# A change to a kernel

A Trainium2 kernel in raw Bass. Each change is traced through the code before it is run; then its result is given, and at the end why.

## The inputs

From the reference program:

~~~python
kernel_name = 'mk_recurrent_d2_jaxref_r8_2f9d27'
~~~

The reference program's inputs, by name, type and shape:

~~~text
L0_attn_x: float32 [2, 1024, 128]
L0_attn_W_dq: float32 [64, 128]
L0_attn_W_uq: float32 [128, 64]
L0_attn_W_dkv: float32 [64, 128]
L0_attn_W_uk: float32 [128, 64]
L0_attn_W_uv: float32 [128, 64]
L0_attn_W_o: float32 [128, 128]
L0_ffn_w_gate: float32 [352, 128]
L0_ffn_w_up: float32 [352, 128]
L0_ffn_w_down: float32 [128, 352]
L1_attn_Wq: float32 [6, 128, 128]
L1_attn_bq: float32 [6, 128]
L1_attn_Wk: float32 [6, 128, 128]
L1_attn_bk: float32 [6, 128]
L1_attn_Wv: float32 [6, 128, 128]
L1_attn_bv: float32 [6, 128]
L1_attn_Wo: float32 [6, 128, 128]
L1_attn_bo: float32 [6, 128]
L1_attn_g1: float32 [6, 128]
L1_attn_be1: float32 [6, 128]
L1_attn_W1: float32 [6, 128, 512]
L1_attn_b1: float32 [6, 512]
L1_attn_W2: float32 [6, 512, 128]
L1_attn_b2: float32 [6, 128]
L1_attn_g2: float32 [6, 128]
L1_attn_be2: float32 [6, 128]
L1_attn_gf: float32 [128]
L1_attn_bf: float32 [128]
L1_ffn_gate_w: float32 [128, 32]
L1_ffn_shared_gate_w: float32 [128, 256]
L1_ffn_shared_up_w: float32 [128, 256]
L1_ffn_shared_down_w: float32 [256, 128]
L1_ffn_routed_gate_w: float32 [32, 128, 256]
L1_ffn_routed_up_w: float32 [32, 128, 256]
L1_ffn_routed_down_w: float32 [32, 256, 128]
~~~

## The kernel

This version passes the check below. Parts that the changes do not touch are left out, as marked.

~~~python
from contextlib import ExitStack
import concourse.bass as bass
from concourse import mybir
F32 = mybir.dt.float32
BF16 = mybir.dt.bfloat16
U32 = mybir.dt.uint32
I32 = mybir.dt.int32
ALU = mybir.AluOpType
ACT = mybir.ActivationFunctionType
X = mybir.AxisListType.X
P = 128
B, T, C = 2, 1024, 128
# ... lines 13 to 36 left out
def pool_constants(pool, g):
    zeroed = 0
    for t, value in ((g.ident, 0.0), (g.minus_half, -0.5), (g.ones16, 1.0), (g.mask_tok, 0.0), (g.mask_key, 0.0), (g.zeros, 0.0),
# ... lines 40 to 43 left out
    pool.affine_select(out=g.ident, in_=g.ident, compare_op=ALU.not_equal, fill=1.0, base=0,
# ... lines 45 to 63 left out
def dve_masks(dve, g):
    dve.wait_ge(g.s_const, 8)
    dve.tensor_copy(g.ident16, g.ident).then_inc(g.s_mask, 1)
    dve.tensor_copy(g.mask_tok16, g.mask_tok).then_inc(g.s_mask, 1)
    dve.tensor_copy(g.mask_key16, g.mask_key).then_inc(g.s_mask, 1)
    dve.tensor_copy(g.block_mask.rearrange("p (h m) -> p h m", m=D),
                    g.head_mask.unsqueeze(2).to_broadcast([P, H, D])).then_inc(g.s_mask, 1)
    dve.tensor_reduce(g.var_mask, g.head_mask.rearrange("p (r v) -> p v r", v=VAR), X, ALU.max).then_inc(g.s_mask, 1)
    dve.wait_ge(g.s_mask, 5)
    dve.tensor_copy(g.quad_mask.rearrange("p (v m) -> p v m", m=D),
                    g.var_mask.unsqueeze(2).to_broadcast([P, VAR, D])).then_inc(g.s_mask, 1)
# ... lines 75 to 100 left out
def attention_and_ffn(nc, g, new_sem, x, a, f):
# ... lines 102 to 112 left out
    PIECES = sorted([(at, "w", n) for n, at in enumerate(W_AT)] + [(at, "x", n) for n, at in enumerate(X_AT)])
# ... lines 114 to 165 left out
    out_normed = new_sem("out_normed")
# ... lines 167 to 219 left out
    with ExitStack() as ctx:
# ... lines 221 to 234 left out
        p2 = [ps(f"p2_{i}", [P, 512]) for i in range(2)]
        po = ps("po", [P, 512])
        ptr = ps("ptr", [P, 4, 4, 32])
# ... lines 238 to 258 left out
        pw = [p1[0][:, 0, :], p1[0][:, 1, :], ptr[:, :, :, :].rearrange("p a b c -> p (a b c)")]
        pp = [p1[1][:, 0, :], p1[1][:, 1, :], p1[0][:, 0, :], p1[0][:, 1, :]]
        pt = [p2[0], p2[1]]
        pv = [po[:, :].rearrange("p (n c) -> p n c", c=C), ptr[:, :, :, :].rearrange("p a b c -> p a (b c)")]
# ... lines 263 to 274 left out
        def pe_weights(pe):
            pe.wait_ge(g.s_const, 1)
            pe.wait_ge(w_loaded, 16 * 6)
            for s, (out, lhs, rhs) in enumerate(steps):
# ... lines 279 to 283 left out
                if rhs is None:
                    pe.transpose(o, lhs[:, :], g.ident).then_inc(w_pe, 1)
                else:
                    pe.matmul(o, lhs[:, :], rhs[:, :], start=True, stop=True).then_inc(w_pe, 1)
        def pe_turn_x(pe, b):
# ... lines 289 to 291 left out
            for k in range(4):
                last = pe.transpose(pt[b % 2][:, P * k:P * k + P], g.xn[:, 4 * b + k, :], g.ident)
# ... lines 294 to 406 left out
        def score_bank(i, n):
            if last(i) and n % 4 >= 2:
                return p1[1][:, n % 4 - 2, :]
            return p2[n % 2]
        def pe_turn_xq(pe, n):
            buf = bank_free(pe, ("xt", 0, n))
            pe.wait_ge(q_done, 1 + PIECES.index((X_AT[n], "x", n)))
            for k in range(2):
                last = pe.transpose(buf[:, 0, P * k:P * k + P], g.xn[:, 2 * n + k, :], g.ident)
            last.then_inc(xt_turned, 1)
        def pe_turn_w(pe, n):
            buf = bank_free(pe, ("wt", 0, n))
            pe.wait_ge(q_done, 1 + PIECES.index((W_AT[(2, 3, 5)[n]], "w", (2, 3, 5)[n])))
            if n < 2:
                for k in range(5 * n, (5, 8)[n]):
                    at = WROWS * (k - 5 * n)
                    last = pe.transpose(buf[:, 0, at:at + WROWS], w_gu[:, C * k:C * k + C], g.ident[0:WROWS, 0:WROWS])
            else:
                for c, (lo, w) in enumerate(CHUNKS):
                    last = pe.transpose(buf[0:w, 0, P * c:P * c + P], w_dn[:, lo:lo + w], g.ident)
# ... lines 427 to 434 left out
        def pe_turn_h(pe, t):
            buf = bank_free(pe, ("turn", 0, t))
            pe.wait_ge(h_quant, t + 1)
            for c, (lo, w) in enumerate(CHUNKS):
                last = pe.transpose(buf[0:w, 0, P * c:P * c + P], hid_q[:, t % 2, lo:lo + w], g.ident)
# ... lines 440 to 447 left out
        def pe_params(pe):
            buf = bank_free(pe, ("params", 0, 0))
            pe.wait_ge(g.params_cols_in, 16 * 7)
            pe.transpose(buf[:, 0, 0:10 * LAYERS], g.by_row, g.ident[0:10 * LAYERS, 0:10 * LAYERS]).then_inc(params_turned, 1)
        def pe_units(pe, G, sub):
            for kind, i, n in units_at(G, sub):
                if kind == "max":
                    pe_unit(pe, i, n)
                if kind == "top0":
                    pe_max_half(pe, n)
                if kind == "top":
                    pe_max(pe, i)
                if kind == "wt":
                    pe_turn_w(pe, n)
                if kind == "xt":
                    pe_turn_xq(pe, n)
                if kind == "up":
                    pe_up(pe, n)
                if kind == "turn":
                    pe_turn_h(pe, n)
                if kind == "down":
                    pe_down(pe, n)
                if kind == "params":
                    pe_params(pe)
        def pe_unread(pe, bank, n):
            for _ in range(n):
                pe.matmul(bank, g.ident16, g.ident16.unsqueeze(1).to_broadcast([P, 4, P]), start=True, stop=True)
        def pe_unit(pe, i, u):
            qt, heads = UNITS[u]
            pe_unread(pe, ptr[:, :, :, :].rearrange("p k r m -> p k (r m)"), UNREAD.get((i, u), 0))
            buf = bank_free(pe, ("max", i, u))
            if u == 0:
                after(pe, packed, i, PACKED, 0)
            keys = (qt + 1) * P
            for n, h in enumerate(heads):
                for lo in range(0, keys, 512):
                    w = min(512, keys - lo)
                    bank = n + lo // 512
                    diag = lo + w == keys
                    last = pe.matmul(buf[:, bank, 0:w], q_at(i, h, qt * P, P, KROWS), k_at(i, h, lo, w, KROWS),
                                     start=True, stop=not diag)
                    if diag:
                        last = pe.matmul(buf[:, bank, w - P:w], g.ident16, g.mask_tok16, start=False, stop=True)
            last.then_inc(sc1_ready, 1)
        def pe_max_half(pe, f):
            pe_unread(pe, ptr[:, :, :, :].rearrange("p k r m -> p k (r m)"), 5)
            buf = bank_free(pe, ("top0", 0, f))
            pe.wait_ge(sc1_reduced, (LOW, NU)[f])
            pe.transpose(buf[0:16, 0, 0:P], rowmax[:, f, :, :].rearrange("p r t -> p (r t)"), g.ident).then_inc(max0_turned, 1)
        def pe_max(pe, i):
            buf = bank_free(pe, ("top", i, 0))
            after(pe, sc1_reduced, i, NU, NU)
            pe.transpose(buf[0:32, 0, 0:P], rowmax[:, :, :, :].rearrange("p f r t -> p (f r t)"), g.ident).then_inc(max_turned, 1)
        def pe_scores(pe, i, s, r):
            q, kt = STEPS[s]
            j = max(0, kt - 4 * q)
            n = 4 * s + r
            if not last(i) or n < 2:
                after(pe, exp_done, i, 4 * NS, n - 1)
            elif n < 4:
                released(pe, LAST_USER[1])
            else:
                after(pe, exp_done, i, 4 * NS, n - 3)
            bank = score_bank(i, n)
            done = pe.matmul(bank[:, P * j:512], k_at(i, r, kt * P, P), q_at(i, r, 512 * q + P * j, 512 - P * j),
                             start=True, stop=kt < 4 * q)
            if kt >= 4 * q:
                done = pe.matmul(bank[:, P * j:P * j + P], g.ident16, g.mask_key16, start=False, stop=True)
            done.then_inc(sc2_ready, 1)
        def pe_values(pe, i, s):
            q, kt = STEPS[s]
            j = max(0, kt - 4 * q)
            if s == 0:
                after(pe, v_staged, i, 1, 5)
            if kt == 0:
                after(pe, out_kept, i, 2, q)
            for r in range(4):
                after(pe, exp_done, i, 4 * NS, 4 * s + r + 1)
                last = pe.matmul(po[32 * r:32 * r + 32, P * j:512], v_now[i % 2][:, r, kt, :], probs[:, 4 * (s % 2) + r, P * j:512],
                                 start=kt == 0, stop=kt == 4 * q + 3)
            last.then_inc(pv_done, 1)
        def pe_turn(pe, i, q):
            after(pe, out_kept, i, 2, q + 1)
            after(pe, out_normed, i, 2, q)
            for k in range(4):
# ... lines 533 to 538 stand in the diff
                pe_units(pe, NS * i + s, -1)
                if first(i) and s in (0, 4):
                    pe.wait_ge(max0_row, (16, 32)[s // 4])
                pe_scores(pe, i, s, 0)
                pe_scores(pe, i, s, 1)
                pe_units(pe, NS * i + s, 0)
                if s > 0:
                    pe_values(pe, i, s - 1)
                if s == 4 and not first(i):
                    pe_turn(pe, i - 1, 1)
                if s == 8:
                    pe_turn(pe, i, 0)
                pe_scores(pe, i, s, 2)
                pe_units(pe, NS * i + s, 1)
                pe_scores(pe, i, s, 3)
                pe_units(pe, NS * i + s, 2)
            pe_values(pe, i, NS - 1)
        def act_units(act, G):
            for kind, _, n in units_at(G, 0):
                if kind == "xt":
                    act.wait_ge(xt_turned, n + 1)
                    act.activation(x_qt[:, XQ * n:XQ * n + XQ], bank_of(("xt", 0, n))[:, 0, 0:XQ], ACT.Copy).then_inc(x_staged, 1)
                if kind == "wt":
                    buf = bank_of(("wt", 0, n))
                    act.wait_ge(wt_turned, n + 1)
                    if n < 2:
                        lo, hi = (0, 5 * WROWS, 8 * WROWS)[n:n + 2]
                        act.activation(wt_gu[:, lo:hi], buf[:, 0, 0:hi - lo], ACT.Copy).then_inc(wt_kept, 1)
                    else:
                        act.activation(wt_dn[:, 0:2, :].rearrange("p c n -> p (c n)"), buf[:, 0, 0:2 * P], ACT.Copy)
                        act.activation(wt_dn[0:96, 2, :], buf[0:96, 0, 2 * P:3 * P], ACT.Copy).then_inc(wt_kept, 1)
                if kind == "up":
                    act.wait_ge(gu_ready, n + 1)
                    if n >= 2:
                        act.wait_ge(h_made, n - 1)
                    act.activation(silu[:, n % 2, :], bank_of(("up", 0, n))[:, 0, 0:FF], ACT.Silu).then_inc(silu_done, 1)
                if kind == "turn":
                    buf = bank_of(("turn", 0, n))
                    act.wait_ge(h_turned, n + 1)
                    if n >= 2:
                        act.wait_ge(y_ready, n - 1)
                    act.activation(hid_t[:, n % 2, 0:2, :].rearrange("p c n -> p (c n)"), buf[:, 0, 0:2 * P], ACT.Copy).then_inc(h_kept, 1)
                    act.activation(hid_t[0:96, n % 2, 2, :], buf[0:96, 0, 2 * P:3 * P], ACT.Copy).then_inc(h_kept, 1)
                if kind == "down":
                    act.wait_ge(y_ready, n + 1)
                    act.activation(g.gate[:, C * n:C * n + C], bank_of(("down", 0, n))[:, 0, 0:C], ACT.Copy).then_inc(y_kept, 1)
                if kind == "params":
                    pt_cols = bank_of(("params", 0, 0))[:, 0, 0:10 * LAYERS]
                    act.wait_ge(params_turned, 1)
                    act.activation(g.cols, pt_cols, ACT.Copy)
                    act.activation(g.cols_neg, pt_cols[:, 0:2 * LAYERS], ACT.Copy, scale=-1.0)
                    act.activation(g.cols_up, pt_cols[:, 0:2 * LAYERS], ACT.Identity, bias=g.ones[:, 0:1]).then_inc(params_kept, 1)
            if G in UP_AT[1:]:
                act_silu(act, UP_AT.index(G) - 1)
        def act_silu(act, b):
            here = g.gate[:, 4 * C * b:4 * C * b + 4 * C]
            act.wait_ge(y_kept, 4 * b + 4)
            act.activation(here, here, ACT.Silu).then_inc(y_silu, 1)
        def act_item(act, i):
            for s, (q, kt) in enumerate(STEPS):
                j = max(0, kt - 4 * q)
                for r in range(4):
                    n = 4 * s + r
                    after(act, sc2_ready, i, 4 * NS, n + 1)
                    if r == 0:
                        after(act, pv_done, i, NS, s - 1)
                    act.activation(probs[:, 4 * (s % 2) + r, P * j:512], score_bank(i, n)[:, P * j:512], ACT.Exp).then_inc(exp_done, 1)
                    if r == 1:
                        act_units(act, NS * i + s)
                if s == 0 and not first(i):
                    act_keep(act, i - 1, 1)
                if s == 4:
                    act_keep(act, i, 0)
        def act_keep(act, i, q):
            after(act, pv_done, i, NS, 4 if q == 0 else NS)
            after(act, out_turned, i, 2, q)
            act.activation(out_t[:, :], po[:, :], ACT.Copy).then_inc(out_kept, 1)
        def dve_unit(dve, i, u):
            qt, heads = UNITS[u]
            h, n, keys = heads[0], len(heads), (qt + 1) * P
# ... lines 619 to 659 left out
        def dve_norm(dve, i, q):
            after(dve, out_turned, i, 2, q + 1)
            if q == 1:
                after(dve, out_normed, i, 2, 1)
            else:
                after(dve, out_normed, i, 2, 0)
            dve.reciprocal(rden[:, :, :], ptr[:, :, :, D]).then_inc(out_link, 1)
            after(dve, out_link, i, 2, q + 1)
            for k in range(4):
                last = dve.tensor_tensor(g.attn[:, (i * TB + 4 * q + k) * 32:(i * TB + 4 * q + k + 1) * 32].rearrange("p (r m) -> p r m", m=D),
                                         ptr[:, k, :, 0:D], rden[:, k, :].unsqueeze(2).to_broadcast([P, 4, D]), ALU.mult)
            last.then_inc(out_normed, 1)
# ... lines 672 to 685 left out
        def dve_piece_scale(dve, p):
            _, kind, n = PIECES[p]
# ... lines 688 to 698 left out
        def pool_piece_norm(pool, p):
            _, kind, n = PIECES[p]
# ... lines 701 to 703 left out
            pool.tensor_tensor(three(xq_work[0:rows, 0:width]), three(here),
                               xq_inv[0:rows, 0:width // FB].unsqueeze(2).to_broadcast([rows, width // FB, FB]), ALU.mult).then_inc(q_normed, 1)
        def dve_piece_round(dve, p):
            _, kind, n = PIECES[p]
# ... lines 708 to 715 left out
        def pool_piece_dequant(pool, p):
            _, kind, n = PIECES[p]
# ... lines 718 to 720 left out
            pool.tensor_tensor(three(here), three(xq_work[0:rows, 0:width]),
                               xq_scale[0:rows, 0:width // FB].unsqueeze(2).to_broadcast([rows, width // FB, FB]), ALU.mult).then_inc(q_done, 1)
        def spread(t, n):
            return t[:, n % 2, :].unsqueeze(2).to_broadcast([P, FF // FB, FB])
# ... lines 725 to 755 left out
        def dve_sum(dve, b):
# ... lines 757 to 761 left out
            after(dve, out_normed, 4 * seq + 3, 2, half + 1)
# ... lines 763 to 777 left out
        def dve_quantise(dve, G, half):
            for p, (at, _, _) in enumerate(PIECES):
# ... lines 780 to 811 left out
        def pool_item(pool, i):
            for s in range(NS):
# ... lines 814 to 816 left out
                for p, (at, _, _) in enumerate(PIECES):
# ... lines 818 to 826 left out
                if G - 1 in SUM_AT:
                    pool_rstd1(pool, SUM_AT.index(G - 1))
        def max_to_pack(sp, i, f, done):
            dst = g.qpack[KROWS:SROWS, i % PACK_RING * 4 * T:(i % PACK_RING + 1) * 4 * T]
            sp.dma_start(dst.rearrange("p (r f n) -> p r f n", r=4, f=2)[:, :, f, :],
                         g.max_dram[2 * i + f].rearrange("p (r t) q -> p r (t q)", r=4)).then_inc(done, 16)
        def sp_max_half(sp, f):
            sp.wait_ge(max0_split, f + 1)
            sp.dma_start(g.max_dram[f].rearrange("p n q -> n p q"), max_part[0:16, :, :]).then_inc(max0_stored, 16)
            sp.wait_ge(max0_stored, 16 * f + 16)
            max_to_pack(sp, 0, f, max0_row)
        def sp_max(sp, i):
            after(sp, max_split, i - 1, 1, 1)
            for f in range(2):
                sp.dma_start(g.max_dram[2 * i + f].rearrange("p n q -> n p q"), max_part[16 * f:16 * f + 16, :, :]).then_inc(max_stored, 16)
            after(sp, max_stored, i - 1, 32, 32)
            for f in range(2):
                max_to_pack(sp, i, f, max_row)
        def pool_stage(pool, i):
            after(pool, pv_done, i, NS, -NS)
            pool.tensor_copy(v_now[i % 2][:, :, :, 0:D].rearrange("p r t m -> p (r t) m"),
                             g.v_aug[:, i * 4 * TB * D:(i + 1) * 4 * TB * D].rearrange("p (a m) -> p a m", m=D)).then_inc(v_staged, 1)
        with nc.Block() as block:
            @block.sync
            def _(sp):
                for b in range(4):
                    sp.dma_start(g.x[:, 4 * b:4 * b + 4, :], x[:, 4 * b:4 * b + 4, :]).then_inc(x_in[b], 16)
                sp.dma_start(w_gu[:, 0:4 * C].rearrange("p (g k) -> p g k", k=C), f.w_gate.rearrange("(g p) k -> p g k", p=WROWS)).then_inc(fw_in, 16)
                sp.dma_start(w_gu[:, 4 * C:8 * C].rearrange("p (g k) -> p g k", k=C), f.w_up.rearrange("(g p) k -> p g k", p=WROWS)).then_inc(fw_in, 16)
                sp.dma_start(w_dn[:, :], f.w_down).then_inc(fw_in, 16)
                sp.wait_ge(g.s_zero, 3)
                sp.dma_start(g.kpack[KROWS:SROWS, :].rearrange("p (r n) -> p r n", n=512),
                             g.ones16.unsqueeze(1).to_broadcast([3, PACK_RING * 4 * T // 512, 512])).then_inc(ones_in, 16)
                sp_stores(sp, 0)
                sp.wait_ge(stored[0], 16 * 6)
                pack(sp, g, 0, packed_first, range(0, 6))
                sp_stores(sp, 1)
                pack(sp, g, 1, packed, range(0, 3))
                sp_max_half(sp, 0)
                pack(sp, g, 1, packed, range(3, 9))
                sp_max_half(sp, 1)
                for i in range(ITEMS):
                    if not first(i):
                        sp_max(sp, i)
                    if i + 2 < ITEMS:
                        if i + 2 == 4:
                            sp.wait_ge(stored[1], 16 * 6)
                        sp.wait_ge(packed, PACKED * (i + 1))
                        after(sp, sc2_ready, i, 4 * NS, (3 - PACK_RING) * 4 * NS)
                        pack(sp, g, i + 2, packed)
                    if i == 2:
                        load_transformer_params(sp, g, f.next)
                    if i == 3:
                        clear_slots(sp, g)
                sp.wait_ge(max0_row, 32)
                sp.wait_ge(max_row, 32 * (ITEMS - 1))
            @block.tensor
            def _(pe):
                pe_weights(pe)
                pe.wait_ge(w_kept, len(steps))
                pe_turn_x(pe, 0)
                pe_turn_x(pe, 1)
                pe_project(pe, 0)
                pe_project(pe, 1)
                pe_turn_x(pe, 2)
                pe_turn_x(pe, 3)
                pe_project(pe, 2)
                pe_project(pe, 3)
                pe.wait_ge(g.s_mask, 3)
                pe_unread(pe, p2[0][:, :].rearrange("p (k n) -> p k n", n=P), 18)
                pe.wait_ge(rest1, 8)
                pe.wait_ge(vkept, NQ)
                pe.wait_ge(packed_first, PACKED - 16 * 6)
                pe.wait_ge(packed_pool, 16 * 6)
                for u in range(LOW):
                    pe_unit(pe, 0, u)
                pe_max_half(pe, 0)
                for u in range(LOW, REST[0][0]):
                    pe_unit(pe, 0, u)
                pe.wait_ge(ones_in, 16)
# ... lines 907 to 912 stand in the diff
                    act.dma_start(t[:, :], src).then_inc(w_loaded, 16)
                act_weights(act)
                act_turned_x(act, 0)
                act_turned_x(act, 1)
                act_parts(act, 0)
                act_values(act, 0)
                act_values(act, 1)
                act_turned_x(act, 2)
                act_turned_x(act, 3)
                act_parts(act, 1)
                act.wait_ge(stored[0], 16 * 6)
                act_values(act, 2)
                act_values(act, 3)
                act.wait_ge(stored[1], 16 * 6)
                for i in range(ITEMS):
                    act_item(act, i)
                act_keep(act, ITEMS - 1, 1)
                act_silu(act, 3)
            @block.vector
            def _(dve):
                dve_stats(dve, 0)
                dve_stats(dve, 1)
                dve_normed(dve, 0)
                dve_normed(dve, 1)
                dve_stats(dve, 2)
                dve_stats(dve, 3)
                dve_parts(dve, 0)
                dve_normed(dve, 2)
                dve_normed(dve, 3)
                dve_parts(dve, 1)
                dve_masks(dve, g)
                for u in range(LOW):
                    dve_unit(dve, 0, u)
                dve_max_half(dve, 0)
                for u in range(LOW, REST[0][0]):
                    dve_unit(dve, 0, u)
                for i in range(ITEMS):
                    dve_item(dve, i)
                dve_norm(dve, ITEMS - 1, 1)
                dve_sum(dve, 3)
                dve_sum_normed(dve, 3)
            @block.gpsimd
            def _(pool):
                pool_constants(pool, g)
                for b in range(4):
                    pool_rstd0(pool, b)
                pool_masks(pool, g)
                for v in v_now:
                    pool.memset(v[:, :, :, D:D + 1], 1.0).then_inc(v_staged, 1)
                    pool.memset(v[:, :, :, D + 1:], 0.0).then_inc(v_staged, 1)
                pool.wait_ge(ones_in, 16)
                pool.wait_ge(stored[0], 16 * 6)
                pack(pool, g, 0, packed_pool, range(6, 9))
                pool.wait_ge(vkept, NQ)
                pool_stage(pool, 0)
                for i in range(ITEMS):
                    pool_item(pool, i)
                pool.memset(g.eps, ATT_EPS)
                pool.wait_ge(g.params_rows_in, 16 * 9)
                pool.tensor_tensor(g.rows[:, 3, :], g.rows[:, 3, :], g.b2_rows, ALU.add)
                pool_rstd1(pool, 3)
LAYERS = 6
DFF = 512
CH = 64
NCH = 512 // CH
ATT_EPS = 1e-6
VAR = 4
DVE_VARS, ACT_VARS, POOL_VARS = [0, 1], [2], [3]
G1, BE1, G2, BE2 = (LAYERS * n for n in range(2, 6))
B1 = LAYERS * 6
def transformer_and_mixture(nc, g, new_sem, a):
    s = Shared()
    s.flip_ready = new_sem("lt_flip_ready")
    s.flip_kept = new_sem("lt_flip_kept")
    s.flip_turned = new_sem("lt_flip_turned")
    s.x_ready = new_sem("lt_x_ready")
    s.xt_ready = new_sem("lt_xt_ready")
    s.wa_in = new_sem("lt_wa_in")
    s.wb1_in = new_sem("lt_wb1_in")
    s.wb2_in = new_sem("lt_wb2_in")
# ... lines 993 to 1039 left out
    s.xb_done = new_sem("lt_xb_done")
# ... lines 1041 to 1092 left out
    with ExitStack() as ctx:
# ... lines 1094 to 1147 left out
        pj = [ps("pj0"), ps("pj1")]
        pa = ps("pa", (P, 2, 512))
        pn, pst = ps("pn"), ps("pst")
        pb = [ps("pb0"), ps("pb1")]
        p_gu, p_x, p_d = pj, [pa[:, 0, :], pa[:, 1, :]], [pn, pst]
        def pe_project_q(pe, l, k):
# ... lines 1154 to 1158 left out
            pe.matmul(pj[0][:, :], wq[:, :], x_t[:, k, :], start=True, stop=True).then_inc(s.proj_q, 1)
        def pe_project_k(pe, l, k):
            t = l * 4 + k
            after(pe, s.ln_done, t, 1, 0)
            pe.matmul(pj[1][:, :], wk[:, :], x_t[:, k, :], start=True, stop=True).then_inc(s.proj_k, 1)
        def pe_values(pe, l, k):
            t = l * 4 + k
            after(pe, s.q_done, t, 1, 1)
            for ch in range(NCH):
                for par in range(2):
                    last = pe.matmul(pj[0][64 * par:64 * par + 64, CH * ch:CH * ch + CH], x_t[:, k, CH * ch:CH * ch + CH],
                                     wv[:, :].rearrange("c (q a m) -> c q a m", a=2, m=D)[:, :, par, :], start=True, stop=True)
            last.then_inc(s.v_proj, 1)
        def pe_keys(pe, l, k):
# ... lines 1173 to 1176 left out
            for half in range(2):
                for c in range(4):
                    ch = 4 * half + c
                    last = pe.transpose(pj[half][0:64, P * c:P * c + P], k_t[k % 2][:, CH * ch:CH * ch + CH], g.ident)
                last.then_inc(s.kd_turned, 1)
        def pe_den(pe, l, k):
# ... lines 1183 to 1185 left out
            pe.matmul(pj[1][:, :], g.block_mask, qk_c[:, :], start=True, stop=True).then_inc(s.den_ready, 1)
# ... lines 1187 to 1222 left out
        def pe_update(pe, l, k, ch):
            t = l * 4 + k
            if ch == 0:
                after(pe, s.kd_kept, t, 2, 2)
                after(pe, s.st_kept, t, NCH, 0)
                if HALF(k) == 1:
                    for r in range(4):
                        rows_ = slice(32 * r, 32 * r + 32)
                        pe.matmul(pst[rows_, 0:32], g.ident[rows_, rows_], carry[rows_, SEQ(k), :], start=True, stop=False, skip_group_check=True)
            else:
                after(pe, s.st_kept, t, NCH, ch)
            for r in range(4):
                v = v_st[k % 2][:, ch, r, :, :]
                v = bass.AP(v.tensor, v.offset, [v.ap[0], [32 + 2 * D, 2], [1, 2 * D]])
                last = pe.matmul(pst[32 * r:32 * r + 32, 0:32].rearrange("p (w m) -> p w m", w=2), k_d[k % 2][:, ch, 32 * r:32 * r + 32], v,
                                 start=ch == 0 and HALF(k) == 0, stop=True, skip_group_check=True)
            last.then_inc(s.st_ready, 1)
        def pe_out(pe, l, k):
            t = l * 4 + k
            if k == 0:
                after(pe, s.wb1_in, l, 32, 32)
            after(pe, s.y_done, t, 1, 1)
            after(pe, s.r2_done, t, 1, 0)
            for j in range(4):
                last = pe.matmul(pb[0][:, P * j:P * j + P], y_t[:, P * j:P * j + P], wo[:, :], start=True, stop=True)
            last.then_inc(s.o_ready, 1)
        def pe_turn(pe, l, k, xh_done, bank_free, per, c, done):
            t = l * 4 + k
            after(pe, xh_done, t, 4, 4)
            if bank_free is s.xt_ready:
                pe.wait_ge(s.xt_ready, min(t + 4, 4 * LAYERS))
            else:
                after(pe, bank_free, t, per, c)
            for j in range(4):
                last = pe.transpose(pb[1][:, P * j:P * j + P], xh[:, j, :], g.ident)
            last.then_inc(done, 1)
        def pe_up(pe, l, k, c):
            t = l * 4 + k
            if c == 0:
                after(pe, s.y1t_done, t, 1, 1)
                after(pe, s.r1_done, t, 1, 1)
            if c >= 2:
                after(pe, s.gelu_done, t, 4, c - 1)
            pe.matmul(pb[c % 2][:, :], w1[:, P * c:P * c + P], y1_t[:, :], start=True, stop=True).then_inc(s.h_ready, 1)
        def pe_down(pe, l, k, j):
            t = l * 4 + k
            if j == 0:
                if k == 0:
                    after(pe, s.wb2_in, l, 16, 16)
                after(pe, s.gelu_done, t, 4, 4)
            for c in range(4):
                last = pe.matmul(pb[0][:, P * j:P * j + P], h_t[:, c, P * j:P * j + P], w2[:, c, :], start=c == 0, stop=c == 3)
            if j == 3:
                last.then_inc(s.f_ready, 1)
        flips = [pj[0], pj[1], pn, pst]
        xn_banks = [pa[:, 0, :], pa[:, 1, :], pn, pst]
        def pe_first_flip(pe, k):
            for j in range(4):
                n = TB * SEQ(k) + TB - 1 - (4 * HALF(k) + j)
                last = pe.matmul(flips[k][:, P * j:P * j + P], g.rev, g.xn[:, n, :], start=True, stop=True)
            last.then_inc(s.flip_ready, 1)
        def pe_first_turn(pe, k):
            pe.wait_ge(s.flip_kept, k + 1)
            if k >= 2:
                pe.wait_ge(s.xt_ready, k - 1)
            for j in range(4):
                last = pe.transpose(pb[k % 2][:, P * j:P * j + P], x_tok[:, k, j, :], g.ident)
            last.then_inc(s.flip_turned, 1)
        def pe_route_turn(pe, b):
            if b >= 2:
                pe.wait_ge(s.flip_kept, b + 1)
            for j in range(4):
                last = pe.transpose(xn_banks[b][:, P * j:P * j + P], g.xn[:, 4 * b + j, :], g.ident)
            last.then_inc(r.xn_turned, 1)
        def pe_route_gate(pe, ch):
            if ch == 0:
                pe.wait_ge(r.xn_kept, 4)
                pe.wait_ge(r.small_in, 64)
                pe.wait_ge(s.xt_ready, 3)
            for n in range(4 * ch, 4 * ch + 4):
                last = pe.matmul(pb[0][:, E * n:E * n + E], xn_t[:, P * n:P * n + P], gate_w[:, :], start=True, stop=True)
            if ch == 3:
                last.then_inc(r.logits_ready, 1)
        def pe_route_counts(pe):
            pe.wait_ge(r.one_hot_done, 1)
            pe.wait_ge(r.iota_done, 4)
            one = one_hot[:, :, :].rearrange("p a b -> p (a b)")
            pe.matmul(pb[0][:, :], earlier[:, :], one, start=True, stop=True)
            pe.matmul(pb[1][:, :], g.ones, one, start=True, stop=True).then_inc(r.counts_ready, 1)
        def pe_slot(pe, i1, i2, i3, i4):
# ... lines 1313 to 1318 stand in the diff
                    pe_attend(pe, *i2, ch - 1)
                if i2 and ch < NCH:
                    pe_scores(pe, *i2, ch, 1)
                if i2 and ch > 0:
                    pe_update(pe, *i2, ch - 1)
                if i2 == (0, 0) and ch < 4:
                    pe_route_gate(pe, ch)
                if ch == 0:
                    if i2:
                        pe_den(pe, *i2)
                    if i4:
                        for j in range(4):
                            pe_down(pe, *i4, j)
                    if i1:
                        pe_project_q(pe, *i1)
                if ch == 1 and i3:
                    pe_out(pe, *i3)
                if ch == 2 and i1:
                    pe_project_k(pe, *i1)
                if ch == 3 and i4 and i4[0] < LAYERS - 1:
                    pe_turn(pe, *i4, s.xh2_done, s.gelu_done, 4, 4, s.t2_done)
                if ch == 4 and i1:
                    pe_values(pe, *i1)
                if ch == 5 and i3:
                    pe_turn(pe, *i3, s.xh1_done, s.xt_ready, 1, 4, s.t1_done)
                if ch == 6:
                    if i1:
                        pe_keys(pe, *i1)
                    if i3:
                        pe_up(pe, *i3, 0)
                if ch == 7 and i3:
                    pe_up(pe, *i3, 1)
                if ch == 8 and i2 == (0, 0):
                    pe_route_counts(pe)
                if ch == 8 and i3:
                    pe_up(pe, *i3, 2)
                    pe_up(pe, *i3, 3)
        def act_feature(act, l, k, n):
            t = l * 4 + k
            ready, done = ((s.proj_q, s.q_done), (s.proj_k, s.k_done))[n]
            after(act, ready, t, 1, 1)
            after(act, done, t, 1, 0)
            at = LAYERS * n + l
            act.activation(expo[:, n, :], pj[n][:, :], ACT.Relu, bias=g.cols_neg[:, at:at + 1], scale=-1.0).then_inc(s.relu_done, 1)
            after(act, s.relu_done, t, 2, n + 1)
            act.activation(expo[:, n, :], expo[:, n, :], ACT.Exp, scale=-1.0).then_inc(s.qk_exp, 1)
        def mask_q(eng, op, l, k, v, done):
            after(eng, s.q_done, l * 4 + k, 1, 1)
            after(eng, s.a_ready, l * 4 + k, NCH, -NCH)
            if v in POOL_VARS:
                carry_waits(eng, g.carried)
            last = op(qz[k % 2][:, v, :], q_t[k % 2][:, :], g.var_mask[:, v:v + 1])
            if v in (POOL_VARS[-1], ACT_VARS[-1], DVE_VARS[-1]):
                last.then_inc(done, 1)
        def act_keys(act, l, k):
            t = l * 4 + k
            for half in range(2):
                after(act, s.kd_turned, t, 2, half + 1)
                after(act, s.st_ready, t, NCH, -NCH)
                for par in range(2):
                    last = act.activation(k_d[k % 2][64 * par:64 * par + 64, 4 * half:4 * half + 4, :].rearrange("p c f -> p (c f)"),
                                          pj[half][0:64, :], ACT.Copy)
                last.then_inc(s.kd_kept, 1)
        def act_den(act, l, k):
            t = l * 4 + k
            after(act, s.den_ready, t, 1, 1)
            after(act, s.y_done, t, 1, 0)
            act.activation(r_den[:, :], pj[1][:, :], ACT.Ln, bias=g.eps[:, 0:1]).then_inc(s.ln_done, 1)
            after(act, s.ln_done, t, 1, 1)
            act.activation(r_den[:, :], r_den[:, :], ACT.Exp, scale=-1.0).then_inc(s.rden_done, 1)
        def act_turned(act, l, k, ready, out, gain, shift, done):
            t = l * 4 + k
            after(act, ready, t, 1, 1)
            act.activation(out, pb[1][:, :], ACT.Identity, bias=g.cols[:, shift + l:shift + l + 1], scale=g.cols[:, gain + l:gain + l + 1]).then_inc(done, 1)
        def act_gelu(act, l, k, c):
            t = l * 4 + k
            after(act, s.h_ready, t, 4, c + 1)
            after(act, s.f_ready, t, 1, 0)
            act.activation(h_t[:, c, :], pb[c % 2][:, :], ACT.Gelu, bias=g.cols[:, B1 + 4 * l + c:B1 + 4 * l + c + 1]).then_inc(s.gelu_done, 1)
        def act_first_flip(act, k):
            act.wait_ge(s.flip_ready, k + 1)
            act.activation(x_tok[:, k, :, :].rearrange("p n c -> p (n c)"), flips[k][:, :], ACT.Copy).then_inc(s.flip_kept, 1)
        def act_first_turned(act, k):
            act.wait_ge(s.flip_turned, k + 1)
            act.activation(x_t[:, k, :], pb[k % 2][:, :], ACT.Copy).then_inc(s.xt_ready, 1)
# ... lines 1404 to 1406 left out
        def act_route(act, t):
            if t == 0:
                act.wait_ge(r.counts_ready, 1)
                act.activation(n_earlier[:, :, :].rearrange("p a b -> p (a b)"), pb[0][:, :], ACT.Copy).then_inc(r.counts_kept, 1)
                act.activation(n_tile[:, :, :].rearrange("p a b -> p (a b)"), pb[1][:, :], ACT.Copy).then_inc(r.counts_kept, 1)
# ... lines 1412 to 1418 left out
        def act_slot(act, i1, i2, i3, i4):
            mask = lambda o, i, m: act.activation(o, i, ACT.Copy, scale=m)
            if i2:
                act_den(act, *i2)
# ... lines 1423 to 1425 left out
            if i4 and i4[0] < LAYERS - 1:
# ... lines 1427 to 1436 left out
            if i2:
                act_route(act, 4 * i2[0] + i2[1])
# ... lines 1439 to 1442 left out
        def dve_feature(dve, l, k, n):
# ... lines 1444 to 1447 left out
            at = LAYERS * n + l
            dve.scalar_tensor_tensor(out[k % 2][:, :], pj[n][:, :], g.cols_up[:, at:at + 1], expo[:, n, :], ALU.add, ALU.max).then_inc(done, 1)
        def dve_values(dve, l, k):
# ... lines 1451 to 1458 left out
            for par in range(2):
# ... lines 1460 to 1463 left out
                dve.tensor_tensor(out, four(pj[0]), four(bv_now), ALU.add).then_inc(s.v_kept, 1)
        def dve_sum_keys(dve, l, k):
# ... lines 1466 to 1468 left out
            dve.tensor_tensor_scan(k_cum[:, k, :], g.ones[:, 0:1].to_broadcast([C, 512]), k_t[k % 2][:, :], start, ALU.mult, ALU.add).then_inc(s.scan_done, 1)
# ... lines 1470 to 1475 left out
        def dve_chunk(dve, l, k, ch):
# ... lines 1477 to 1479 left out
            dve.tensor_tensor(a_m[:, ch % 2, :, :, :, :].rearrange("p b s w i -> p b (s w) i"),
                              pa[:, :, 0:VAR * CH].rearrange("p r (v i) -> p r v i", i=CH),
                              g.tri_incl.unsqueeze(1).unsqueeze(1).to_broadcast([P, 2, VAR, CH]), ALU.mult).then_inc(s.a_masked, 1)
# ... lines 1483 to 1493 left out
        def dve_residual(dve, l, k, ready, residual_ready, residual, r_done, used, c):
# ... lines 1495 to 1498 left out
            dve.tensor_tensor(res[:, :, :].rearrange("p n c -> p (n c)"), pb[0][:, :], residual, ALU.add).then_inc(r_done, 1)
# ... lines 1500 to 1519 left out
        def dve_out_norm(dve, l, k):
            turned = 0 if l * 4 + k <= 4 * LAYERS - 4 else 4 * LAYERS - 4 - (l * 4 + k)
# ... lines 1522 to 1534 left out
        def dve_route_top(dve, ch):
            wide = [P, NT, E]
            logit = pb[0][:, :].rearrange("p (n e) -> p n e", e=E)
# ... lines 1538 to 1541 left out
            if ch == 5:
                dve.wait_ge(r.top_done, 1)
                link(dve, dve.tensor_tensor(one_hot[:, :, :], logit, top[:, :].unsqueeze(2).to_broadcast(wide), ALU.is_equal))
            if ch == 6:
                link(dve, dve.tensor_tensor(one_hot[:, :, :], one_hot[:, :, :], place[:, :].unsqueeze(1).to_broadcast(wide), ALU.mult))
            if ch == 6:
                link(dve, dve.tensor_reduce(slot_f[:, :], one_hot[:, :, :], X, ALU.max))
            if ch == 7:
                dve.tensor_tensor(one_hot[:, :, :], one_hot[:, :, :], slot_f[:, :].unsqueeze(2).to_broadcast(wide),
                                  ALU.is_equal).then_inc(r.one_hot_done, 1)
        def dve_route(dve, t, ch):
# ... lines 1553 to 1574 left out
            if t == 3 and ch == 1:
                link(dve, dve.tensor_tensor(rank[:, :, :], rank[:, :, :], base[:, :].unsqueeze(1).to_broadcast(wide), ALU.add))
# ... lines 1577 to 1581 left out
            if t == 4 and ch == 5:
                link(dve, dve.tensor_tensor(is_past[:, :, :], tiles_end[:, :].unsqueeze(1).to_broadcast(tall),
                                            number[:, :].unsqueeze(2).to_broadcast(tall), ALU.is_le))
# ... lines 1585 to 1588 left out
        def dve_slot(dve, i1, i2, i3, i4):
            mask = lambda o, i, m: dve.tensor_scalar(o, i, m, None, ALU.mult)
            for ch in range(NCH + 1):
                if i2 and ch < NCH:
                    dve_chunk(dve, *i2, ch)
                if i2 and ch > 0:
                    dve_state(dve, *i2, ch - 1)
                if i2:
                    dve_route(dve, 4 * i2[0] + i2[1], ch)
# ... lines 1598 to 1632 left out
            if i2:
                dve_attended(dve, *i2)
        def row(name, l):
            src = g.rows_f[:, ("gf", "bf").index(name), :] if name[-1] == "f" else g.rows[:, ROWS.index(name), bass.ds(l * C, C)]
            return src.unsqueeze(1).to_broadcast([P, 4, C])
# ... lines 1638 to 1671 left out
        def pool_slot(pool, i1, i2, i3, i4):
# ... lines 1673 to 1685 left out
            if i2:
                pool_bo(pool, *i2)
                pool_route(pool, 4 * i2[0] + i2[1])
# ... lines 1689 to 1695 left out
        def dve_value_bias(dve, l):
            after(dve, s.v_kept, l, 8, 0)
            for par in range(2):
                rows_ = slice(64 * par, 64 * par + 64)
                bias = g.rows[rows_, ROWS.index("bv"), bass.ds(l * C, C)].rearrange("p (q a m) -> p q a m", a=2, m=D)[:, :, par, :]
                dve.tensor_scalar(bv_now[rows_, :].rearrange("p (r q m) -> p r q m", r=NCH, m=D),
                                  bias.unsqueeze(1).to_broadcast([64, NCH, D, D]), 1.0, None, ALU.mult).then_inc(s.ca_now, 1)
# ... lines 1703 to 1712 left out
        def slots(slot, eng):
            def item(l, k, ahead):
                n = k + ahead
                at = (l + n // 4, n % 4)
                if isinstance(l, int) and not 0 <= 4 * at[0] + at[1] < 4 * LAYERS:
# ... lines 1718 to 1722 left out
            for l in range(LAYERS):
                layer(l)
        LAST = 4 * LAYERS
        LAST2, LAST3 = (LAYERS - 1, 2), (LAYERS - 1, 3)
# ... lines 1727 to 1762 left out
        def pe_turn_x(pe, k):
# ... lines 1764 to 1766 left out
            pe.transpose(p_x[k % 2][:, 0:P], xs_buf[:, k % 8, :], g.ident).then_inc(m.x_turned, 1)
# ... lines 1768 to 1794 left out
        def pe_flip(pe, k):
# ... lines 1796 to 1798 left out
            for j in range(4):
                last = pe.matmul(pb[k % 2][:, P * (3 - j):P * (3 - j) + P], g.rev, x_b[:, k, j, :], start=True, stop=True)
# ... lines 1801 to 1817 left out
        def pe_shared(pe):
            for k in range(2 * NQ):
# ... lines 1820 to 1822 left out
                pe.matmul(pj[k % 2][:, :], sg_w[:, P * c:P * c + P], xn_t[:, 512 * b:512 * b + 512], start=True, stop=True)
# ... lines 1824 to 1828 left out
        def pe_shared_down(pe, b):
# ... lines 1830 to 1834 left out
            for n in range(4 * b, 4 * b + 4):
                for c in range(2):
                    last = pe.matmul([pn, pst, pb[0], pb[1]][b][:, C * (n % 4):C * (n % 4) + C],
# ... lines 1838 to 1857 left out
        def act_between(act, k):
# ... lines 1859 to 1863 left out
            for tile in FLIP_AT.get(k, ()):
                act.wait_ge(f.flipped, tile + 1)
                n = TB * SEQ(tile) + TB - 4 * HALF(tile) - 4
                act.activation(g.s1[:, n:n + 4, :].rearrange("p n c -> p (n c)"), pb[tile % 2][:, :], ACT.Copy).then_inc(f.kept, 1)
# ... lines 1868 to 1948 left out
        with nc.Block() as block:
            @block.sync
            def _(sp):
# ... lines 1952 to 1955 left out
                for l in range(1, LAYERS):
# ... lines 1957 to 1964 left out
            def _(pe):
# ... lines 1966 to 1989 left out
            def _(act):
# ... lines 1991 to 2012 left out
                for k in range(2 * NQ):
                    b, c = k // 2, k % 2
                    act.wait_ge(f.s_up, k + 1)
                    act.activation(hs_t[:, c, 512 * b:512 * b + 512], pj[k % 2][:, :], ACT.Silu).then_inc(f.s_silu, 1)
# ... lines 2017 to 2021 left out
            def _(dve):
# ... lines 2023 to 2042 left out
                for b in range(5):
                    if b < 4:
# ... lines 2045 to 2047 left out
                        dve.tensor_tensor(four, four, [pn, pst, pb[0], pb[1]][b][:, :], ALU.add).then_inc(f.summed, 1)
# ... lines 2049 to 2057 left out
            def _(pool):
# ... lines 2059 to 2093 left out
def load_transformer_params(sp, g, a):
    for n, src in enumerate((a.bq, a.bk, a.g1, a.be1, a.g2, a.be2)):
        sp.dma_start(g.by_row[n * LAYERS:(n + 1) * LAYERS, :], src).then_inc(g.params_cols_in, 16)
    sp.dma_start(g.by_row[6 * LAYERS:10 * LAYERS, :], a.b1.rearrange("l (c p) -> (l c) p", p=P)).then_inc(g.params_cols_in, 16)
    for n, src in enumerate((a.bv, a.bo, a.g1, a.be1, a.g2, a.be2, a.b2)):
        row = g.rows[:, n, :] if n < len(ROWS) else g.b2_rows
        sp.dma_start(row, bass.AP(src.tensor, src.offset, [[0, P], [1, LAYERS * C]])).then_inc(g.params_rows_in, 16)
# ... lines 2101 to 2108 left out
def clear_slots(sp, g):
    for k in range(NK // 8):
        sp.dma_start(g.xs_dram[8 * P * k:8 * P * k + 8 * P, :].rearrange("(p j) c -> p j c", p=P),
                     g.zeros.unsqueeze(1).to_broadcast([P, 8, C])).then_inc(g.slots_cleared, 16)
def recurrent_two_layer_kernel(nc, x, W_dq, W_uq, W_dkv, W_uk, W_uv, W_o, ffn_w_gate, ffn_w_up, ffn_w_down,
# ... lines 2114 to 2116 left out
    with ExitStack() as ctx:
# ... lines 2118 to 2122 left out
        g.ident = sb(ctx, "ident", [P, P])[:, :]
# ... lines 2124 to 2139 left out
        g.rows = sb(ctx, "rows", [P, len(ROWS), LAYERS * C])[:, :, :]
        g.rows_f = sb(ctx, "rows_f", [P, 2, C])[:, :, :]
        g.cols = sb(ctx, "cols", [C, 10 * LAYERS])[:, :]
        g.cols_neg, g.cols_up = sb(ctx, "cols_neg", [C, 2 * LAYERS])[:, :], sb(ctx, "cols_up", [C, 2 * LAYERS])[:, :]
# ... lines 2144 to 2148 left out
        with ExitStack() as inner:
            g.gate = sb(inner, "gate", [P, NT * C])[:, :]
            g.by_row = sb(inner, "params_by_row", [10 * LAYERS, C])[:, :]
            g.b2_rows = sb(inner, "b2_rows", [P, LAYERS * C])[:, :]
            with ExitStack() as scope:
                g.mask_tok, g.mask_key = sb(scope, "mask_tok", [P, P])[:, :], sb(scope, "mask_key", [P, P])[:, :]
                g.ident16, g.ones16 = sb(scope, "ident16", [P, P], BF16)[:, :], sb(scope, "ones16", [3, 512], BF16)[:, :]
# ... lines 2156 to 2202 left out
~~~

## The check

Each version is built for the chip and then run in the instruction-level simulator with its race detector on. The run must end, and the outputs must be finite and agree with the reference within bounds. A version can fail by a data race, a semaphore race, a deadlock, NaN or inf, wrong values, a read of memory that it has not written, or a refusal by the build. The simulator fills memory that was never written with NaN and refuses most reads of bytes that still belong to an earlier tile.

## Change 1, to the kernel above

~~~diff
--- before.py
+++ after.py
@@ -533,6 +533,9 @@
                 last = pe.transpose(ptr[:, k, :, :].rearrange("p r m -> p (r m)"), out_t[:, P * k:P * k + P], g.ident)
             last.then_inc(out_turned, 1)
         def pe_item(pe, i):
+            if i == 1:
+                pe.wait_ge(out_normed, 1)
+                pe_unread(pe, ptr[:, :, :, :].rearrange("p k r m -> p k (r m)"), 4)
             if not first(i):
                 after(pe, max_row, i - 1, 32, 32)
             for s in range(NS):
@@ -907,6 +910,7 @@
                 for i in range(ITEMS):
                     pe_item(pe, i)
                 pe_turn(pe, ITEMS - 1, 1)
+                pe_unread(pe, p2[0][:, :].rearrange("p (k n) -> p k n", n=P), 28)
             @block.scalar
             def _(act):
                 for t, src in ((w_uq, a.W_uq), (w_o, a.W_o), (w_dq, a.W_dq), (w_dkv, a.W_dkv), (w_uv, a.W_uv), (w_uk, a.W_uk)):
@@ -1313,6 +1317,9 @@
             if i3 == (0, 0):
                 pe.wait_ge(r.counts_kept, 2)
             for ch in range(NCH + 1):
+                if i2 == (LAYERS - 1, 3) and ch in (3, 4, 5):
+                    for _ in range((6, 2, 2)[ch - 3]):
+                        pe.matmul(pb[1][:, 0:P], g.ident, g.ident, start=True, stop=True)
                 if i2 and ch < NCH:
                     pe_scores(pe, *i2, ch, 0)
                 if i2 and ch > 0:
~~~

### Trace

1. Hunk 1, `pe_item`: at `i == 1`, the PE waits `out_normed >= 1`, then issues four matmuls over all of PSUM `ptr`, reading `g.ident16`. Hunk 2, end of the PE's first block: 28 matmuls over `p2[0]`, also reading `g.ident16`. Hunk 3, `pe_slot`: at `i2 == (LAYERS - 1, 3)`, before chunks 3, 4 and 5, six, two and two matmuls write `pb[1][:, 0:P]` from `g.ident`. No increment is added anywhere.

2. Hunk 1, operands. The stationary operand is BF16 [128,128]; the moving operand is a broadcast [128,4,128], 512 columns. The output `p k (r m)` is [128,4,128] fp32, 2 KiB, one bank. `start=True` overwrites, so nothing old is accumulated. `g.ident16` is written by `dve_masks`, and the PE has already passed `pe.wait_ge(g.s_mask, 3)`.

3. Hunk 1, readers of `ptr`. Does DVE still read the bank? `pe_turn(pe, 0, 0)` runs at item 0, s = 8 and fills it. `dve_norm(0, 0)` reads it with `reciprocal`, then with four `tensor_tensor` instructions; only the fourth does `last.then_inc(out_normed, 1)`. The Trainium skill says VectorE's queue is strict FIFO, so the value 1 covers the four multiplies and the reciprocal, whose result is itself awaited through `out_link`. The next fill is `pe_turn(pe, 0, 1)` at item 1, s = 4, later on the same PE queue. The data lost was already consumed.

4. Can another increment satisfy that wait? The printed increment of `out_normed` is in `dve_norm`. The second needs `out_turned` 2, issued at item 1, s = 4, after this wait. At the wait the value can be only 0 or 1, and the old `pe_turn(0, 1)` waits for the same 1.

5. Can the wait block for ever? It moves an existing requirement from item 1, s = 4 back to s = 0. `dve_norm(0, 0)` needs `out_turned` 1, already issued in item 0, with its ACT copy fed by `act_keep(act, 0, 0)` at s = 4. A cycle would need DVE to await item 1's PE units before reaching this norm. The body of `dve_item` is left out. The printed parts show the norm's producer three steps before item 0 ends, and no wait inside the norm on item 1 work. A cycle is not shown, but this remains unproven.

6. Hunk 2. Is a score in `p2[0]` still being read? In the last item `score_bank` gives `p2[0]` for n % 4 = 0: n = 0, 4, ..., 44 with NS = 12 from the two query halves' 4 + 8 key tiles. `pe_values(pe, i, 11)` waits `exp_done` through 48 for that item, past n = 44. The units index `buf[:, 0, ...]`, a three-dimensional buffer, whereas `p2[i]` is `[P, 512]`. All ACT reads visible for `p2[0]` are finished.

7. Do these unsignalled matmuls leak past the block? The tensors outlive the printed `nc.Block()`, whose end separates the engines. Later bank occupants are written first by TensorE, whose matmuls complete in program order according to the Trainium skill. The `ident16` read lies inside the attention block, before its scope closes. No further risk is visible in the printed code.

8. Hunk 3, previous use. In slot i2 = (5,3), the pipeline gives i3 = (5,2), i4 = (5,1). The previous slot's chunk 8 ran `pe_up(5,1,3)`, into `pb[1]`, read by `act_gelu` c = 3. In this slot chunk 0 runs `pe_down(5,1,0)`, which does `after(pe, s.gelu_done, t, 4, 4)`. All four gelus, so the read of `pb[1]`, are complete before chunk 3.

9. Hunk 3, later uses. At chunk 3 `pe_turn(*i4)` is skipped, because `i4[0] < LAYERS - 1` is 5 < 5. At chunk 5 the two new matmuls precede `pe_turn(*i3)`, which refills all 512 columns; `pe_up(...,1)` follows at chunk 7 after `y1t_done`. No live value lies between chunk 3 and chunk 5. Routing reads of `pb[1]` belong to slot (0,0), guarded by `counts_kept`. The flip uses of `pb[tile%2]` have their placement left out, though the existing chunk 5 transpose uses the same bank in that slot.

10. Is hunk 3 legal and local? `g.ident` is fp32 [128,128] and the output is 128 fp32 columns in one bank. `start=True` clears only that bank's bits; the neighbouring open accumulation in `pst` is another PSUM tensor, so its carried state is not touched. Chunks 3 to 5 each occur once.

11. Weighing: the riskiest access is the overwrite of `ptr`, closed by `pe.wait_ge(out_normed, 1)`; the residual doubt is the unseen place of `dve_norm(0, 0)` in `dve_item`. The forecast is that all added matmuls write dead banks and the version passes.

Verdict before the run: it passes the check (chance of passing: 84 in 100).

### Result

The version passed the check. It also gave the right result on a Trainium2 chip.

## Why change 1 passed

A near version failed with a data race:

~~~text
RaceCondition: Single-core race (core 0)
READ(g_ident16) without proper synchronization with prior op WRITE(lt_x_b) which is Pool instruction #309, but this READ is only synchronized with Pool instructions through #308.
Prior Instruction I-20977 :  PL TensorTensor out=[dt.float32@lt_x_b_set+1024:[[2048, 128], [1, 512]]] in=[dt.float32@lt_x_tok_set+1024:[[2048, 128], [1, 512]], dt.float32@g_rows_set+1408:[[4608, 128], [0, 4], [1, 128]]] op=AluOpType.add  update:S[lt_xb_done]++1
[cut]
~~~

From that version to this one:

~~~diff
--- before.py
+++ after.py
@@ -1320,6 +1320,5 @@
                 if i2 == (LAYERS - 1, 3) and ch in (3, 4, 5):
                     for _ in range((6, 2, 2)[ch - 3]):
-                        pe.matmul(pj[1][:, :].rearrange("p (k n) -> p k n", n=P), g.ident16,
-                                  g.ident16.unsqueeze(1).to_broadcast([P, 4, P]), start=True, stop=True)
+                        pe.matmul(pb[1][:, 0:P], g.ident, g.ident, start=True, stop=True)
                 if i2 and ch < NCH:
                     pe_scores(pe, *i2, ch, 0)
~~~

The easiest place to break was the operand of the extra matmuls in `pe_slot`, which run in the second phase. `g.ident16` is made by `sb(scope, "ident16", [P, P], BF16)` inside `with ExitStack() as scope:`. `g.ident` is made by `sb(ctx, "ident", [P, P])[:, :]` in the outer stack, so it stays allocated, and `pe_keys` also uses it in that phase.

The near version read `g.ident16` there. Its message pairs that read with Pool instruction #309, the `TensorTensor` that writes `lt_x_b` and updates `lt_xb_done`; the read was ordered only through #308. The two names thus share bytes: the scope had closed and its space was reused. The deciding rule comes from the code's scopes and the message.

The output bank must be dead too. In slot (5,3), `pe_down` at chunk 0 waits `after(pe, s.gelu_done, t, 4, 4)`, so the gelu reads of `pb[1]` are over before chunk 3. At chunk 5 the new matmuls precede `pe_turn`, which refills the bank. The near version also wrote `pj[1]`, but the message names no fault on that bank.

The trace in hindsight. The forecast was right. Steps 8 and 9 argued that `pb[1]` is dead in chunks 3 to 5, with the placement of the flips left open, and step 3 showed that `ptr` has been read. The trace reached the scope question only for hunk 2, in step 7: "before its scope closes". Step 10 gave the dtype and shape of `g.ident` but never asked whether it still owns its bytes in the second phase, which was the risk that broke the near version. Step 5 left open the place of `dve_norm(0, 0)` in the unprinted `dve_item`; the pass settles that no deadlock arises. Step 8's slot mapping (i3 and i4) rests on unprinted lines.

To carry over. When filler matmuls are added in a later phase of a raw kernel, check which `ExitStack` allocated each operand and whether it is still open there, as well as whether the output bank is dead.
